# A change to a kernel

A Trainium2 kernel in raw Bass. Each change is traced through the code before it is run; then its result is given, and at the end why.

## The inputs

The reference program's inputs, by name, type and shape:

~~~text
dense_ctx: float32 [512, 16]
ids: int32 [512, 32]
tbl_0: float32 [1250, 32]
tbl_1: float32 [125000, 32]
tbl_2: float32 [125000, 32]
tbl_3: float32 [125000, 32]
tbl_4: float32 [12500, 32]
tbl_5: float32 [12500, 32]
tbl_6: float32 [1250, 32]
tbl_7: float32 [1250, 32]
tbl_8: float32 [125000, 32]
tbl_9: float32 [12500, 32]
tbl_10: float32 [12500, 32]
tbl_11: float32 [125000, 32]
tbl_12: float32 [12500, 32]
tbl_13: float32 [1000, 32]
tbl_14: float32 [125000, 32]
tbl_15: float32 [1000, 32]
tbl_16: float32 [12500, 32]
tbl_17: float32 [125000, 32]
tbl_18: float32 [1000, 32]
tbl_19: float32 [12500, 32]
tbl_20: float32 [1000, 32]
tbl_21: float32 [1000, 32]
tbl_22: float32 [1000, 32]
tbl_23: float32 [1000, 32]
tbl_24: float32 [1250, 32]
tbl_25: float32 [1000, 32]
tbl_26: float32 [1250, 32]
tbl_27: float32 [1000, 32]
tbl_28: float32 [1000, 32]
tbl_29: float32 [1000, 32]
tbl_30: float32 [1250, 32]
tbl_31: float32 [1250, 32]
W_top1: float32 [272, 512]
b_top1: float32 [512]
W_top2: float32 [512, 256]
b_top2: float32 [256]
W_top3: float32 [256, 1]
L0_rec_filter_0: float32 [1, 1024, 128]
L0_rec_filter_1: float32 [1, 4096, 128]
~~~

## The kernel

This version passes the check below.

~~~python
from contextlib import ExitStack
import numpy as np
import concourse.bass as bass
from concourse import mybir
F32 = mybir.dt.float32
F32R = mybir.dt.float32r
I32 = mybir.dt.int32
U32 = mybir.dt.uint32
ALU = mybir.AluOpType
ACT = mybir.ActivationFunctionType
AX = mybir.AxisListType
B, F, D, N, DENSE = 512, 32, 32, 128, 16
TOP1, TOP2 = 512, 256
P = 128
BT = P // D
TILES = B // BT
TG = 4
GROUPS = TILES // TG
COLS = TG * P
KP = 5
SH = P // F
BANK = 512
HB = BANK // N
NK = F // HB
RING = 6
SLOTS = 3
BUFS = 3
LASTK = KP - 1
WHOLE = 2
SPLIT = KP - WHOLE
WARM_UP = 22
W1_LOADS = 4
ACT_BANKS = ((0, 1, 3, 5, 6),) * TG
DVE_BANKS = tuple(tuple(k for k in range(NK) if k not in a) for a in ACT_BANKS)
FOLD = F // 4
HALVES = 2
def signals(banks, g, u, k):
    if k < 0:
        g, u, k = (g, u - 1, k + NK) if u else (g.plus(-1), TG - 1, k + NK)
    return g.times(sum(map(len, banks)), sum(map(len, banks[:u])) + sum(x <= k for x in banks[u]))
class Group:
    def __init__(self, i, r):
        self.i, self.r = (i if 0 <= r < SLOTS else i + r // SLOTS), r % SLOTS
    def plus(self, n):
        return Group(self.i, self.r + n)
    def times(self, k, add=0):
        return self.i * (SLOTS * k) + (self.r * k + add)
    def uses(self, k):
        return self.i * k + k
def wait(engine, semaphore, value):
    if not isinstance(value, int) or value > 0:
        engine.wait_ge(semaphore, value)
def over_groups(engine, body):
    body(Group(0, 0), 0)
    body(Group(0, 1), 1)
    loops = (GROUPS - 2) // SLOTS - 1
    with engine.Fori(0, loops) as i:
        for r in range(2, 2 + SLOTS):
            body(Group(i, r), None)
    for g in range(2 + SLOTS * loops, GROUPS):
        body(Group(g // SLOTS, g % SLOTS), g)
LAST = Group((GROUPS - 1) // SLOTS, (GROUPS - 1) % SLOTS)
def tower(nc, ids, bounds, copy_of, table, dense_t, w0a, w0b, w1, wt1, bt1, wt2, bt2, wt3, y):
    ctx = ExitStack()
    with ctx:
        def sb(name, shape, dt=F32):
            return ctx.enter_context(nc.sbuf_tensor(name, shape, dt))
        def sem(name):
            return ctx.enter_context(nc.semaphore(name))
        et = nc.dram_tensor("et_scratch", [2 * F, B * D], F32, kind="Internal").ap()
        ids_sb = sb("ids_sb", [P, TILES], I32)
        idf = sb("idf", [P, TILES])
        neg = sb("neg", [P, TILES])
        bounds_sb = sb("bounds_sb", [P, 3])
        rows = sb("rows", [P, TILES], U32)
        rows_now = sb("rows_now", [P, SLOTS, TG], U32)
        gat = sb("gat", [P, SLOTS, TG * D])
        es = sb("es", [P, SLOTS, TG, F])
        first = sb("first", [P, COLS])
        second = sb("second", [P, KP, COLS])
        z = sb("z", [P, KP, COLS])
        z_hi = sb("z_hi", [P, KP, COLS], F32R)
        z_lo = sb("z_lo", [P, KP, COLS], F32R)
        copy_sb = sb("copy_sb", [P, 2])
        c = sb("c", [P, COLS])
        c_hi = sb("c_hi", [P, SLOTS, COLS], F32R)
        c_lo = sb("c_lo", [P, SLOTS, COLS], F32R)
        w0_sum = sb("w0_sum", [P, KP, N])
        w0_hi = sb("w0_hi", [P, KP, N], F32R)
        w0_lo = sb("w0_lo", [P, KP, N], F32R)
        w1_hi = sb("w1_hi", [P, F, N], F32R)
        w1_lo = sb("w1_lo", [P, F, N], F32R)
        prod = sb("prod", [P, BUFS, F // 2, N, 2])
        csum = sb("csum", [P, N, 2])
        c1 = sb("c1", [P, 2, N])
        ones_b = sb("ones_b", [P, BT])
        h0 = sb("h0", [P, B])
        hd = sb("hd", [DENSE, B])
        wt1_sb = sb("wt1_sb", [P, 2, TOP1])
        wt1_d = sb("wt1_d", [DENSE, TOP1])
        bt1_sb = sb("bt1_sb", [P, TOP1 // P])
        wt2_sb = sb("wt2_sb", [P, TOP1 // P, TOP2])
        bt2_sb = sb("bt2_sb", [P, TOP2 // P])
        wt3_sb = sb("wt3_sb", [P, TOP2 // P])
        y_sb = sb("y_sb", [1, B])
        w1_raw, w0_raw = (prod[:, b, :, :, :].rearrange("p a n t -> p (a n t)").rearrange("p (h n) -> p h n", n=N)
                          for b in range(2))
        w0a_sb = w0_raw[:, 0:KP, :]
        w0b_sb = w0_raw[:, KP:2 * KP, :]
        a1 = z[:, 0:4, :]
        a1_hi, a1_lo = (x[:, 0:TOP1 // P * HB, :].rearrange("p (k h) n -> p k (h n)", h=HB) for x in (w1_hi, w1_lo))
        a2 = second[:, 0:2, :]
        wt2_hi, wt2_lo = (x[:, 0:2, :].rearrange("p a (k n) -> p (a k) n", n=TOP2) for x in (z_hi, z_lo))
        wt1_hi, wt1_lo = z_hi[:, 2, :], z_lo[:, 2, :]
        h1_hi, h1_lo = z_hi[:, 3, :], z_lo[:, 3, :]
        ps_y = ctx.enter_context(nc.psum_tensor("ps_y", [P, RING, BANK], F32))
        ps_c = ctx.enter_context(nc.psum_tensor("ps_c", [P, COLS], F32))
        ps_h1 = ctx.enter_context(nc.psum_tensor("ps_h1", [P, B], F32))
        ids_in = sem("ids_in")
        w0_in = sem("w0_in")
        w1_in = [sem(f"w1_in{n}") for n in range(W1_LOADS)]
        top_in = sem("top_in")
        rows_step = sem("rows_step")
        w_ready = sem("w_ready")
        w1_hi_ready = sem("w1_hi_ready")
        w0_step = sem("w0_step")
        ones_zeroed = sem("ones_zeroed")
        csum_zeroed = sem("csum_zeroed")
        rows_staged = sem("rows_staged")
        pool_passed = sem("pool_passed")
        sp_passed = sem("sp_passed")
        gathered = [sem(f"gathered{s}") for s in range(SLOTS)]
        et_written = sem("et_written")
        pairs_in = [sem(f"pairs_in{k}") for k in range(KP)]
        es_ready = sem("es_ready")
        z_ready = sem("z_ready")
        z_hi_ready = sem("z_hi_ready")
        z_lo_ready = sem("z_lo_ready")
        l0_done = sem("l0_done")
        c_ready = sem("c_ready")
        c_hi_ready = sem("c_hi_ready")
        c_lo_ready = sem("c_lo_ready")
        first_c_hi = sem("first_c_hi")
        first_c = sem("first_c")
        first_c_lo = sem("first_c_lo")
        h0_done = sem("h0_done")
        y_ready = sem("y_ready")
        act_scaled = sem("act_scaled")
        dve_scaled = sem("dve_scaled")
        folded = sem("folded")
        reduced = sem("reduced")
        c1_ready = sem("c1_ready")
        h1_done = sem("h1_done")
        h1_hi_ready = sem("h1_hi_ready")
        h1_lo_ready = sem("h1_lo_ready")
        top_hi_ready = sem("top_hi_ready")
        top_lo_ready = sem("top_lo_ready")
        a1_hi_ready = sem("a1_hi_ready")
        a1_ready = sem("a1_ready")
        a1_lo_ready = sem("a1_lo_ready")
        mm_top = sem("mm_top")
        act_top = sem("act_top")
        y_out = sem("y_out")
        block = ctx.enter_context(nc.Block())
        def buffer_of(g, u):
            return (TG * g.r + u) % BUFS
        def before(g, u, n=1):
            return (g, u - n) if u >= n else (g.plus(-1), u + TG - n)
        def bank_of(g, u, k):
            return (NK * (TG * g.r + u) + k) % RING
        free = [ps_y[:, bank_of(LAST, TG - 1, k), :] for k in range(NK - RING, NK)]
        ps_a1, ps_a2 = free[:TOP1 // P], free[TOP1 // P:]
        @block.sync
        def _(sp):
            sp.dma_start(ids_sb[:, :], ids).then_inc(ids_in, 16)
            sp.dma_start(bounds_sb[:, :], bounds).then_inc(ids_in, 16)
            sp.dma_start(w0a_sb, w0a).then_inc(w0_in, 16)
            sp.dma_start(w0b_sb, w0b).then_inc(w0_in, 16)
            sp.dma_start(copy_sb[:, :], copy_of).then_inc(w0_in, 16)
            for n in range(W1_LOADS):
                fields = slice(n * F // W1_LOADS, (n + 1) * F // W1_LOADS)
                sp.dma_start(w1_raw[:, fields, :], w1[:, fields, :]).then_inc(w1_in[n], 16)
            def pairs(g):
                cols = g.times(COLS)
                sp.wait_ge(gathered[g.r], g.uses(16 * TG))
                sp.sem_inc(sp_passed, 1)
                for copy in range(2):
                    here = et[copy * F:(copy + 1) * F, bass.ds(cols, COLS)].rearrange("f (b c) -> b f c", b=BT)
                    sp.dma_start(here, gat[:, g.r, :]).then_inc(et_written, 16)
                sp.wait_ge(et_written, g.times(32, 32))
                sp.sem_inc(sp_passed, 1)
                wait(sp, z_ready, g.times(KP))
                sp.sem_inc(sp_passed, 1)
                row = B * D
                lead = et[0:1, bass.ds(cols, COLS)]
                def shifted(rows_on, step):
                    return bass.AP(tensor=lead.tensor, offset=lead.offset + rows_on * row,
                                   ap=[[row, F], [step, SH], [1, COLS]])
                sp.dma_start(first[:, :], shifted(0, 0)).then_inc(pairs_in[0], 16)
                for k in range(KP):
                    sp.dma_start(second[:, k, :], shifted(SH * k, row if k < LASTK else 0)).then_inc(pairs_in[k], 16)
            pairs(Group(0, 0))
            for g in range(1, SLOTS):
                pairs(Group(0, g))
            sp.dma_start(wt1_sb[:, :, :], wt1[0:2 * P, :].rearrange("(k p) n -> p k n", p=P)).then_inc(top_in, 16)
            sp.dma_start(wt1_d[:, :], wt1[2 * P:2 * P + DENSE, :]).then_inc(top_in, 16)
            sp.dma_start(wt2_sb[:, :, :], wt2.rearrange("(k p) n -> p k n", p=P)).then_inc(top_in, 16)
            sp.dma_start(wt3_sb[:, :], wt3).then_inc(top_in, 16)
            sp.dma_start(bt1_sb[:, :], bt1).then_inc(top_in, 16)
            sp.dma_start(bt2_sb[:, :], bt2).then_inc(top_in, 16)
            sp.dma_start(hd[:, :], dense_t).then_inc(top_in, 16)
            def body(g, number):
                if number is None or number + SLOTS < GROUPS:
                    pairs(g.plus(SLOTS))
            over_groups(sp, body)
            sp.wait_ge(act_top, 3)
            sp.dma_start(y, y_sb[:, :]).then_inc(y_out, 16)
            sp.wait_ge(y_out, 16)
        @block.gpsimd
        def _(pool):
            def gather(g, tiles):
                if 0 in tiles:
                    stage(g)
                for u in tiles:
                    pool.indirect_dma_start(
                        out=gat[:, g.r, u * D:(u + 1) * D], out_offset=None, in_=table,
                        in_offset=bass.IndirectOffsetOnAxis(ap=rows_now[:, g.r, u:u + 1], axis=0),
                    ).then_inc(gathered[g.r], 16)
            def stage(g):
                if not isinstance(g.i, int) or g.i > 0:
                    pool.wait_ge(es_ready, g.times(1, 1 - SLOTS))
                    pool.wait_ge(et_written, g.times(32, 32 * (1 - SLOTS)))
                nc.gpsimd.tensor_copy(rows_now[:, g.r, :], rows[:, bass.ds(g.times(TG), TG)]).then_inc(rows_staged, 1)
                pool.wait_ge(rows_staged, g.times(1, 1))
                pool.sem_inc(pool_passed, 1)
            def split_z(g, k):
                pool.wait_ge(z_hi_ready, g.times(SPLIT, k + 1 - WHOLE))
                wait(pool, l0_done, g.times(1))
                nc.gpsimd.tensor_tensor(z_lo[:, k, :], z[:, k, :], z_hi[:, k, :].bitcast(F32),
                                        ALU.subtract).then_inc(z_lo_ready, 1)
            def multiply(g, k):
                pool.wait_ge(pairs_in[k], g.times(32, 32) if k == 0 else g.times(16, 16))
                if k < WHOLE:
                    wait(pool, l0_done, g.times(1))
                else:
                    wait(pool, z_lo_ready, g.times(SPLIT, k + 1 - KP))
                nc.gpsimd.tensor_tensor(z[:, k, :], first[:, :], second[:, k, :], ALU.mult).then_inc(z_ready, 1)
            def fold(g, u):
                last_bank = 2 * FOLD // HB - 1
                pool.wait_ge(act_scaled, signals(ACT_BANKS, g, u, last_bank))
                pool.wait_ge(dve_scaled, signals(DVE_BANKS, g, u, last_bank))
                buf = buffer_of(g, u)
                low, high = prod[:, buf, 0:FOLD // 2, :, :], prod[:, buf, FOLD // 2:FOLD, :, :]
                nc.gpsimd.tensor_tensor(high, high, low, ALU.add).then_inc(folded, 1)
            pool.wait_ge(rows_step, 5)
            for g in range(SLOTS):
                gather(Group(0, g), range(TG))
            Z_AT_FIRST = {0: ((1, 0), (1, 1), (1, 2)), 1: ((1, 3), (1, 4)), 3: ((2, 0),)}
            Z_LO_AT_FIRST = {1: (2,), 2: (3, 4)}
            Z_AT = {0: ((1, 1), (1, 2), (1, 3)), 1: ((1, 4),), 3: ((2, 0),)}
            Z_LO_AT = {1: (2, 3), 2: (4,)}
            def body(g, number):
                more = number is None or number + 1 < GROUPS
                for u in range(TG):
                    products = (Z_AT_FIRST if number == 0 else Z_AT).get(u, ())
                    splits = (Z_LO_AT_FIRST if number == 0 else Z_LO_AT).get(u, ()) if more else ()
                    for n in range(max(len(products), len(splits))):
                        if n < len(products) and (number is None or number + products[n][0] < GROUPS):
                            multiply(g.plus(products[n][0]), products[n][1])
                        if n < len(splits):
                            split_z(g.plus(1), splits[n])
                    if u >= 2 and (number is None or number + SLOTS < GROUPS):
                        gather(g.plus(SLOTS), ((0, 1), (2, 3))[u - 2])
                    fold(g, u)
                    if number == GROUPS - 1 and u >= 2:
                        low, whole, high = ((wt2_lo, wt2_sb[:, :, :], wt2_hi), (wt1_lo, wt1_sb[:, 1, :], wt1_hi))[u - 2]
                        pool.wait_ge(top_hi_ready, u - 1)
                        nc.gpsimd.tensor_tensor(low, whole, high.bitcast(F32), ALU.subtract).then_inc(top_lo_ready, 1)
            over_groups(pool, body)
        @block.scalar
        def _(act):
            def split_z(g, k):
                act.wait_ge(z_ready, g.times(KP, k + 1))
                wait(act, l0_done, g.times(1))
                nc.scalar.activation(z_hi[:, k, :], z[:, k, :], ACT.Copy,
                                     scale=copy_sb[:, 0:1] if k == LASTK else 1.0).then_inc(z_hi_ready, 1)
            def rectify(g, tiles=slice(0, TG), hi_ready=c_hi_ready, ready=c_ready):
                act.wait_ge(l0_done, g.times(1, 1))
                cols = slice(tiles.start * P, tiles.stop * P)
                nc.scalar.activation(c_hi[:, g.r, cols], ps_c[:, cols], ACT.Relu).then_inc(hi_ready, 1)
                wait(act, h0_done, g.times(1))
                nc.scalar.activation(c[:, cols], ps_c[:, cols], ACT.Relu).then_inc(ready, 1)
            def rectify_hi(g):
                act.wait_ge(l0_done, g.times(1, 1))
                nc.scalar.activation(c_hi[:, g.r, :], ps_c[:, :], ACT.Relu).then_inc(c_hi_ready, 1)
            def rectify_whole(g):
                act.wait_ge(c_lo_ready, g.times(1, 1))
                act.wait_ge(h0_done, g.times(1))
                nc.scalar.activation(c[:, :], ps_c[:, :], ACT.Relu).then_inc(c_ready, 1)
            def scale(g, u, k):
                if k == ACT_BANKS[u][0]:
                    if u == 0:
                        act.wait_ge(es_ready, g.times(1, 1))
                    wait(act, reduced, g.times(TG * HALVES, (u + 1 - BUFS) * HALVES))
                act.wait_ge(y_ready, g.times(TG * NK, u * NK + k + 1))
                for j in range(HB):
                    h = HB * k + j
                    last = nc.scalar.activation(prod[:, buffer_of(g, u), h // 2, :, h % 2],
                                                ps_y[:, bank_of(g, u, k), j * N:(j + 1) * N], ACT.Copy,
                                                scale=es[:, g.r, u, h:h + 1])
                last.then_inc(act_scaled, 1)
            for k in range(NK):
                act.wait_ge(w1_in[k * W1_LOADS // NK], 16)
                nc.scalar.activation(w1_hi[:, k * HB:(k + 1) * HB, :], w1_raw[:, k * HB:(k + 1) * HB, :],
                                     ACT.Copy).then_inc(w1_hi_ready, 1)
            for k in range(WHOLE, KP):
                if k == LASTK:
                    act.wait_ge(w0_in, 48)
                split_z(Group(0, 0), k)
            rectify(Group(0, 0), slice(0, 1), first_c_hi, first_c)
            rectify(Group(0, 0), slice(1, TG))
            act.wait_ge(w_ready, 3)
            def body(g, number):
                more = number is None or number + 1 < GROUPS
                for u in range(TG):
                    for k in range(NK):
                        if k in ACT_BANKS[u]:
                            scale(g, u, k)
                        for (n, chunk), at in (Z_HI_AT_FIRST if number == 0 else Z_HI_AT).items():
                            if at == (u, k) and (number is None or number + n < GROUPS):
                                split_z(g.plus(n), chunk)
                        if more and (u, k) == (3, 1):
                            rectify_hi(g.plus(1))
                        if more and (u, k) == (3, 6):
                            rectify_whole(g.plus(1))
            Z_HI_AT_FIRST = {(1, 2): (0, 7), (1, 3): (1, 1), (1, 4): (1, 5)}
            Z_HI_AT = {(1, 2): (0, 4), (1, 3): (0, 6), (1, 4): (1, 5)}
            over_groups(act, body)
            for tiles in (range(TILES - 2), range(TILES - 2, TILES)):
                act.wait_ge(h1_done, tiles.stop)
                cols = slice(BT * tiles.start, BT * tiles.stop)
                nc.scalar.activation(h1_hi[:, cols], ps_h1[:, cols], ACT.Copy).then_inc(h1_hi_ready, 1)
            act.wait_ge(top_in, 7 * 16)
            for j in range(TOP1 // P):
                act.wait_ge(mm_top, j + 1)
                nc.scalar.activation(a1_hi[:, j, :], ps_a1[j], ACT.Relu, bias=bt1_sb[:, j:j + 1]).then_inc(a1_hi_ready, 1)
                nc.scalar.activation(a1[:, j, :], ps_a1[j], ACT.Relu, bias=bt1_sb[:, j:j + 1]).then_inc(a1_ready, 1)
            for j in range(TOP2 // P):
                act.wait_ge(mm_top, 5 + j)
                nc.scalar.activation(a2[:, j, :], ps_a2[j], ACT.Relu, bias=bt2_sb[:, j:j + 1]).then_inc(act_top, 1)
            act.wait_ge(mm_top, 7)
            nc.scalar.activation(y_sb[:, :], ps_c[0:1, :], ACT.Copy).then_inc(act_top, 1)
        @block.vector
        def _(dve):
            dve.wait_ge(ids_in, 32)
            nc.vector.tensor_copy(idf[:, :], ids_sb[:, :]).then_inc(rows_step, 1)
            dve.wait_ge(rows_step, 1)
            nc.vector.tensor_scalar(neg[:, :], idf[:, :], 0.0, bounds_sb[:, 1:2], ALU.is_lt, ALU.mult).then_inc(rows_step, 1)
            dve.wait_ge(rows_step, 2)
            nc.vector.tensor_tensor(idf[:, :], idf[:, :], neg[:, :], ALU.add).then_inc(rows_step, 1)
            dve.wait_ge(rows_step, 3)
            nc.vector.tensor_scalar(neg[:, :], idf[:, :], 0.0, bounds_sb[:, 0:1], ALU.max, ALU.min).then_inc(rows_step, 1)
            dve.wait_ge(rows_step, 4)
            nc.vector.tensor_scalar(rows[:, :], neg[:, :], bounds_sb[:, 2:3], None, ALU.add).then_inc(rows_step, 1)
            nc.vector.memset(csum[:, :, :], 0.0).then_inc(csum_zeroed, 1)
            dve.wait_ge(csum_zeroed, 1)
            nc.vector.memset(ones_b[:, :], 0.0).then_inc(ones_zeroed, 1)
            dve.wait_ge(ones_zeroed, 1)
            for b in range(BT):
                nc.vector.memset(ones_b[b * D:(b + 1) * D, b:b + 1], 1.0).then_inc(ones_zeroed, 1)
            dve.wait_ge(w0_in, 48)
            nc.vector.tensor_tensor(w0_sum[:, :, :], w0a_sb, w0b_sb, ALU.add).then_inc(w0_step, 1)
            dve.wait_ge(w0_step, 1)
            nc.vector.tensor_copy(w0_hi[:, :, :], w0_sum[:, :, :]).then_inc(w0_step, 1)
            dve.wait_ge(w0_step, 2)
            nc.vector.tensor_tensor(w0_lo[:, 0:LASTK, :], w0_sum[:, 0:LASTK, :], w0_hi[:, 0:LASTK, :].bitcast(F32),
                                    ALU.subtract).then_inc(w_ready, 1)
            nc.vector.scalar_tensor_tensor(out=w0_lo[:, LASTK, :], in0=w0_hi[:, LASTK, :].bitcast(F32), scalar=copy_sb[:, 1:2],
                                           in1=w0_sum[:, LASTK, :], op0=ALU.mult, op1=ALU.add).then_inc(w_ready, 1)
            def turn(g):
                dve.wait_ge(gathered[g.r], g.uses(16 * TG))
                nc.vector.transpose(es[:, g.r, :, :].rearrange("p u f -> p (u f)"), gat[:, g.r, :]).then_inc(es_ready, 1)
            def multiply(g, k):
                dve.wait_ge(pairs_in[k], g.times(32, 32) if k == 0 else g.times(16, 16))
                nc.vector.tensor_tensor(z[:, k, :], first[:, :], second[:, k, :], ALU.mult).then_inc(z_ready, 1)
            def split_c(g, tiles=slice(0, TG), ready=c_ready, lo_ready=c_lo_ready):
                dve.wait_ge(ready, g.times(1, 1))
                cols = slice(tiles.start * P, tiles.stop * P)
                nc.vector.tensor_tensor(c_lo[:, g.r, cols], c[:, cols], c_hi[:, g.r, cols].bitcast(F32),
                                        ALU.subtract).then_inc(lo_ready, 1)
            def rest_c(g):
                dve.wait_ge(c_hi_ready, g.times(1, 1))
                nc.vector.scalar_tensor_tensor(out=c_lo[:, g.r, :], in0=ps_c[:, :], scalar=0.0, in1=c_hi[:, g.r, :].bitcast(F32),
                                               op0=ALU.max, op1=ALU.subtract).then_inc(c_lo_ready, 1)
            def sum_h0(g):
                dve.wait_ge(c_ready, g.times(1, 1))
                nc.vector.tensor_reduce(
                    h0[:, bass.ds(g.times(TG * BT), TG * BT)], c[:, :].rearrange("p (t d) -> p t d", d=D),
                    AX.X, ALU.add).then_inc(h0_done, 1)
            def scale(g, u, k):
                if k == DVE_BANKS[u][0]:
                    if u == 0:
                        dve.wait_ge(es_ready, g.times(1, 1))
                    wait(dve, reduced, g.times(TG * HALVES, (u + 1 - BUFS) * HALVES))
                dve.wait_ge(y_ready, g.times(TG * NK, u * NK + k + 1))
                fields = slice(HB * k, HB * (k + 1))
                pairs = slice(HB // 2 * k, HB // 2 * (k + 1))
                nc.vector.tensor_tensor(
                    prod[:, buffer_of(g, u), pairs, :, :],
                    ps_y[:, bank_of(g, u, k), :].rearrange("p (a n t) -> p a n t", n=N, t=2),
                    es[:, g.r, u, fields].rearrange("p (a t) -> p a t", t=2).unsqueeze(2).to_broadcast([P, HB // 2, N, 2]),
                    ALU.mult).then_inc(dve_scaled, 1)
            def reduce(g, u, half):
                if half == 0:
                    dve.wait_ge(folded, g.times(TG, u + 1))
                    dve.wait_ge(act_scaled, signals(ACT_BANKS, g, u, NK - 1))
                    dve.wait_ge(dve_scaled, signals(DVE_BANKS, g, u, NK - 1))
                    wait(dve, c1_ready, g.times(TG, u))
                maps = slice(half * N // HALVES, (half + 1) * N // HALVES)
                nc.vector.tensor_reduce(csum[:, maps, 0], prod[:, buffer_of(g, u), FOLD // 2:F // 2, maps, :].rearrange("p a n t -> p n a t"),
                                        AX.XY, ALU.add).then_inc(reduced, 1)
            def rectify(g, u):
                dve.wait_ge(reduced, g.times(TG * HALVES, (u + 1) * HALVES))
                wait(dve, h1_done, g.times(TG, u - 1))
                nc.vector.tensor_reduce(c1[:, u % 2, :], csum[:, :, :], AX.X, ALU.max).then_inc(c1_ready, 1)
            for k in range(NK):
                dve.wait_ge(w1_hi_ready, k + 1)
                part = slice(k * HB, (k + 1) * HB)
                last = nc.vector.tensor_tensor(w1_lo[:, part, :], w1_raw[:, part, :],
                                               w1_hi[:, part, :].bitcast(F32), ALU.subtract)
            last.then_inc(w_ready, 1)
            turn(Group(0, 0))
            for k in range(KP):
                multiply(Group(0, 0), k)
            for k in range(WHOLE, KP):
                dve.wait_ge(z_hi_ready, k + 1 - WHOLE)
                nc.vector.tensor_tensor(z_lo[:, k, :], z[:, k, :], z_hi[:, k, :].bitcast(F32),
                                        ALU.subtract).then_inc(z_lo_ready, 1)
            split_c(Group(0, 0), slice(0, 1), first_c, first_c_lo)
            split_c(Group(0, 0), slice(1, TG))
            sum_h0(Group(0, 0))
            dve.wait_ge(z_lo_ready, SPLIT)
            dve.wait_ge(w_ready, 3)
            def round_top(out, whole):
                dve.wait_ge(top_in, 7 * 16)
                dve.wait_ge(l0_done, GROUPS)
                nc.vector.tensor_copy(out, whole).then_inc(top_hi_ready, 1)
            def body(g, number):
                more = number is None or number + 1 < GROUPS
                for u in range(TG):
                    for k in range(NK):
                        if k in DVE_BANKS[u]:
                            scale(g, u, k)
                        if k == 2 and not (number == 0 and u < 2):
                            reduce(*before(g, u, 2), 1)
                        if k == 4 and not (number == 0 and u < 2):
                            rectify(*before(g, u, 2))
                        if k == 6 and not (number == 0 and u == 0):
                            reduce(*before(g, u), 0)
                        if number != 0 and (u, k) == (0, 4):
                            sum_h0(g)
                        if number == GROUPS - 1 and (u, k) == (1, 3):
                            round_top(wt2_hi, wt2_sb[:, :, :])
                        if number == GROUPS - 1 and (u, k) == (2, 3):
                            round_top(wt1_hi, wt1_sb[:, 1, :])
                        if more and (u, k) == (2, 3):
                            turn(g.plus(1))
                        if more and (u, k) == (3, 3):
                            rest_c(g.plus(1))
            over_groups(dve, body)
            reduce(LAST, TG - 2, 1)
            rectify(LAST, TG - 2)
            for half in range(HALVES):
                reduce(LAST, TG - 1, half)
            rectify(LAST, TG - 1)
            dve.wait_ge(h1_hi_ready, 2)
            nc.vector.tensor_tensor(h1_lo, ps_h1[:, :], h1_hi.bitcast(F32), ALU.subtract).then_inc(h1_lo_ready, 1)
            for j in range(TOP1 // P):
                dve.wait_ge(a1_ready, j + 1)
                nc.vector.tensor_tensor(a1_lo[:, j, :], a1[:, j, :], a1_hi[:, j, :].bitcast(F32),
                                        ALU.subtract).then_inc(a1_lo_ready, 1)
        @block.tensor
        def _(pe):
            def layer0(g, k):
                if k == 0:
                    wait(pe, c_ready, g.times(1))
                if k < WHOLE:
                    pe.wait_ge(z_ready, g.times(KP, k + 1))
                    nc.tensor.matmul(ps_c[:, :], w0_sum[:, k, :], z[:, k, :].rearrange("p (b u d) -> p u b d", u=TG, b=BT),
                                     start=(k == 0), stop=False)
                    return
                pe.wait_ge(z_lo_ready, g.times(SPLIT, k + 1 - WHOLE))
                high, low = (x[:, k, :].rearrange("p (b u d) -> p u b d", u=TG, b=BT) for x in (z_hi, z_lo))
                if k == LASTK:
                    nc.tensor.matmul(ps_c[:, :], w0_lo[:, k, :], low, start=False, stop=True).then_inc(l0_done, 1)
                    return
                nc.tensor.matmul(ps_c[:, :], w0_hi[:, k, :], high, start=(k == 0), stop=False)
                nc.tensor.matmul(ps_c[:, :], w0_lo[:, k, :], high, start=False, stop=False)
                nc.tensor.matmul(ps_c[:, :], w0_hi[:, k, :], low, start=False, stop=False)
            def layer1(g, u, k, number):
                if number is None or number > 0 or NK * u + k >= RING:
                    wait(pe, act_scaled, signals(ACT_BANKS, g, u, k - RING))
                    wait(pe, dve_scaled, signals(DVE_BANKS, g, u, k - RING))
                out = ps_y[:, bank_of(g, u, k), :]
                hi, lo = (x[:, g.r, u * P:(u + 1) * P] for x in (c_hi, c_lo))
                w_hi, w_lo = (x[:, k * HB:(k + 1) * HB, :].rearrange("p h n -> p (h n)") for x in (w1_hi, w1_lo))
                nc.tensor.matmul(out, hi, w_hi, start=True, stop=False)
                nc.tensor.matmul(out, hi, w_lo, start=False, stop=False)
                if number == 0 and u == 0 and k == 0:
                    pe.wait_ge(first_c_lo, 1)
                elif k == 0 and u == (1 if number == 0 else 0):
                    pe.wait_ge(c_lo_ready, g.times(1, 1))
                nc.tensor.matmul(out, lo, w_hi, start=False, stop=True).then_inc(y_ready, 1)
            def sum_h1(g, u):
                pe.wait_ge(c1_ready, g.times(TG, u + 1))
                nc.tensor.matmul(ps_h1[:, bass.ds(g.times(TG * BT, u * BT), BT)], c1[:, u % 2, :], ones_b[:, :],
                                 start=True, stop=True).then_inc(h1_done, 1)
            pe.wait_ge(ones_zeroed, 1 + BT)
            pe.wait_ge(w_ready, 2)
            pe.wait_ge(es_ready, 1)
            for n in range(WARM_UP):
                nc.tensor.matmul(ps_y[:, 0, :], w0_hi[:, 0, :], w0_hi[:, 0:BANK // N, :].rearrange("p k n -> p (k n)"),
                                 start=True, stop=True)
            for k in range(KP):
                layer0(Group(0, 0), k)
            pe.wait_ge(w_ready, 3)
            Z_USED_AT_FIRST = ((1, 1), (1, 4), (2, 2), (2, 5), (2, 7))
            Z_USED_AT = ((0, 6), (1, 2), (1, 6), (2, 2), (2, 6))
            def body(g, number):
                more = number is None or number + 1 < GROUPS
                z_used_at = Z_USED_AT_FIRST if number == 0 else Z_USED_AT
                for u in range(TG):
                    if number == 0 and u == 0:
                        pe.wait_ge(first_c_hi, 1)
                    elif u == (1 if number == 0 else 0):
                        pe.wait_ge(c_hi_ready, g.times(1, 1))
                    for k in range(NK):
                        layer1(g, u, k, number)
                        if more and (u, k) in z_used_at:
                            layer0(g.plus(1), z_used_at.index((u, k)))
                        if k == 3 and not (number == 0 and u < 3):
                            sum_h1(*before(g, u, 3))
            over_groups(pe, body)
            sum_h1(LAST, TG - 3)
            pe.wait_ge(top_in, 7 * 16)
            pe.wait_ge(h0_done, GROUPS)
            for j in range(TOP1 // P):
                pe.wait_ge(act_scaled, signals(ACT_BANKS, LAST, TG - 1, NK - RING + j))
                pe.wait_ge(dve_scaled, signals(DVE_BANKS, LAST, TG - 1, NK - RING + j))
                cols = slice(j * P, (j + 1) * P)
                nc.tensor.matmul(ps_a1[j], wt1_sb[:, 0, cols], h0[:, :], start=True, stop=False)
                nc.tensor.matmul(ps_a1[j], wt1_d[:, cols], hd[:, :], start=False, stop=False)
            pe.wait_ge(h1_hi_ready, 1)
            sum_h1(LAST, TG - 2)
            sum_h1(LAST, TG - 1)
            pe.wait_ge(top_lo_ready, 2)
            pe.wait_ge(h1_hi_ready, 2)
            for j in range(TOP1 // P):
                nc.tensor.matmul(ps_a1[j], wt1_hi[:, j * P:(j + 1) * P], h1_hi, start=False, stop=False)
                nc.tensor.matmul(ps_a1[j], wt1_lo[:, j * P:(j + 1) * P], h1_hi, start=False, stop=False)
            pe.wait_ge(h1_lo_ready, 1)
            for j in range(TOP1 // P):
                nc.tensor.matmul(ps_a1[j], wt1_hi[:, j * P:(j + 1) * P], h1_lo, start=False, stop=True).then_inc(mm_top, 1)
            for k in range(TOP1 // P):
                pe.wait_ge(a1_hi_ready, k + 1)
                for j in range(TOP2 // P):
                    cols = slice(j * P, (j + 1) * P)
                    nc.tensor.matmul(ps_a2[j], wt2_hi[:, k, cols], a1_hi[:, k, :], start=(k == 0), stop=False)
                    nc.tensor.matmul(ps_a2[j], wt2_lo[:, k, cols], a1_hi[:, k, :], start=False, stop=False)
                pe.wait_ge(a1_lo_ready, k + 1)
                for j in range(TOP2 // P):
                    last = nc.tensor.matmul(ps_a2[j], wt2_hi[:, k, j * P:(j + 1) * P], a1_lo[:, k, :],
                                            start=False, stop=(k == TOP1 // P - 1))
                    if k == TOP1 // P - 1:
                        last.then_inc(mm_top, 1)
            for k in range(TOP2 // P):
                pe.wait_ge(act_top, k + 1)
                last = nc.tensor.matmul(ps_c[0:1, :], wt3_sb[:, k:k + 1], a2[:, k, :],
                                        start=(k == 0), stop=(k == TOP2 // P - 1))
            last.then_inc(mm_top, 1)
def filters_by_bank(w1):
    w = w1.reshape(NK, HB, N, N).transpose(2, 0, 1, 3)
    out = np.empty((N, NK, HB * N), w1.dtype)
    for k in range(NK):
        bank = w[:, k]
        if k in DVE_BANKS[0]:
            bank = bank.reshape(N, HB // 2, 2, N).transpose(0, 1, 3, 2)
        out[:, k] = bank.reshape(N, HB * N)
    return out.reshape(N, F, N)
def pair_rows():
    a = np.full((F, SH, KP), F * F)
    b = np.full((F, SH, KP), F * F)
    for k in range(KP):
        for s in range(SH):
            dist = SH * k + (s if k < LASTK else 0)
            if k == LASTK and s == SH - 1:
                continue
            for h in range(F):
                m = (h + dist) % F
                if dist < F // 2 or (dist == F // 2 and h < F // 2):
                    a[h, s, k] = F * h + m
                    if dist:
                        b[h, s, k] = F * m + h
    return a.reshape(P, KP), b.reshape(P, KP)
def kernel(**inputs):
    import concourse.bacc as bacc
    from concourse.bass_utils import run_bass_kernel_spmd
    x = {name: np.asarray(a) for name, a in inputs.items()}
    tables = [x[f"tbl_{f}"] for f in range(F)]
    counts = np.array([t.shape[0] for t in tables])
    bases = np.cumsum(counts) - counts
    rows_a, rows_b = pair_rows()
    w0 = np.concatenate([x["L0_rec_filter_0"][0], np.zeros((1, N), np.float32)])
    arrays = {
        "ids": np.ascontiguousarray(x["ids"].reshape(TILES, BT, F).transpose(1, 2, 0).reshape(P, TILES)),
        "bounds": np.tile(np.stack([counts - 1, counts, bases], 1).astype(np.float32), (BT, 1)),
        "copy_of": np.tile(np.array([[0, 0], [1, 0], [0, -1], [0, 0]], np.float32), (F, 1)),
        "table": np.concatenate(tables),
        "dense_t": np.ascontiguousarray(x["dense_ctx"].T),
        "w0a": w0[rows_a],
        "w0b": w0[rows_b],
        "w1": filters_by_bank(x["L0_rec_filter_1"][0]),
        "wt1": x["W_top1"],
        "bt1": np.ascontiguousarray(x["b_top1"].reshape(TOP1 // P, P).T),
        "wt2": x["W_top2"],
        "bt2": np.ascontiguousarray(x["b_top2"].reshape(TOP2 // P, P).T),
        "wt3": np.ascontiguousarray(x["W_top3"].reshape(TOP2 // P, P).T),
    }
    nc = bacc.Bacc("TRN2", target_bir_lowering=False, num_devices=1)
    args = [nc.dram_tensor(n, a.shape, mybir.dt.from_np(a.dtype), kind="ExternalInput").ap() for n, a in arrays.items()]
    y = nc.dram_tensor("y", (1, B), F32, kind="ExternalOutput").ap()
    tower(nc, *args, y)
    r = run_bass_kernel_spmd(nc, [arrays], core_ids=[0])
    return r.results[0]["y"].reshape(B, 1)
~~~

## The check

Each version is built for the chip and then run in the instruction-level simulator with its race detector on. The run must end, and the outputs must be finite and agree with the reference within bounds. A version can fail by a data race, a semaphore race, a deadlock, NaN or inf, wrong values, a read of memory that it has not written, or a refusal by the build. The simulator fills memory that was never written with NaN and refuses most reads of bytes that still belong to an earlier tile.

## Change 1, to the kernel above

~~~diff
--- before.py
+++ after.py
@@ -11,6 +11,9 @@
 AX = mybir.AxisListType
 B, F, D, N, DENSE = 512, 32, 32, 128, 16
 TOP1, TOP2 = 512, 256
+STACK = 64 + DENSE + 1
+TOP_LOADS = 6
+KEEP_WARM = 10
 P = 128
 BT = P // D
 TILES = B // BT
@@ -60,7 +63,7 @@
     for g in range(2 + SLOTS * loops, GROUPS):
         body(Group(g // SLOTS, g % SLOTS), g)
 LAST = Group((GROUPS - 1) // SLOTS, (GROUPS - 1) % SLOTS)
-def tower(nc, ids, bounds, copy_of, table, dense_t, w0a, w0b, w1, wt1, bt1, wt2, bt2, wt3, y):
+def tower(nc, ids, bounds, copy_of, table, dense_x, dense_w, w0a, w0b, w1, wt1, wt2, bt2, wt3, y):
     ctx = ExitStack()
     with ctx:
         def sb(name, shape, dt=F32):
@@ -95,10 +98,16 @@
         c1 = sb("c1", [P, 2, N])
         ones_b = sb("ones_b", [P, BT])
         h0 = sb("h0", [P, B])
-        hd = sb("hd", [DENSE, B])
+        dense_x_sb = sb("dense_x_sb", [STACK, B])
+        dense_w_sb = sb("dense_w_sb", [STACK, TOP1])
+        dense_x_r = sb("dense_x_r", [STACK, B], F32R)
+        dense_w_r = sb("dense_w_r", [STACK, TOP1], F32R)
+        h0_hi = sb("h0_hi", [P, B], F32R)
+        h0_lo = sb("h0_lo", [P, B], F32R)
+        h1 = sb("h1", [P, B])
         wt1_sb = sb("wt1_sb", [P, 2, TOP1])
-        wt1_d = sb("wt1_d", [DENSE, TOP1])
-        bt1_sb = sb("bt1_sb", [P, TOP1 // P])
+        wt1_hi = sb("wt1_hi", [P, 2, TOP1], F32R)
+        wt1_lo = sb("wt1_lo", [P, 2, TOP1], F32R)
         wt2_sb = sb("wt2_sb", [P, TOP1 // P, TOP2])
         bt2_sb = sb("bt2_sb", [P, TOP2 // P])
         wt3_sb = sb("wt3_sb", [P, TOP2 // P])
@@ -107,11 +116,9 @@
                           for b in range(2))
         w0a_sb = w0_raw[:, 0:KP, :]
         w0b_sb = w0_raw[:, KP:2 * KP, :]
-        a1 = z[:, 0:4, :]
         a1_hi, a1_lo = (x[:, 0:TOP1 // P * HB, :].rearrange("p (k h) n -> p k (h n)", h=HB) for x in (w1_hi, w1_lo))
         a2 = second[:, 0:2, :]
         wt2_hi, wt2_lo = (x[:, 0:2, :].rearrange("p a (k n) -> p (a k) n", n=TOP2) for x in (z_hi, z_lo))
-        wt1_hi, wt1_lo = z_hi[:, 2, :], z_lo[:, 2, :]
         h1_hi, h1_lo = z_hi[:, 3, :], z_lo[:, 3, :]
         ps_y = ctx.enter_context(nc.psum_tensor("ps_y", [P, RING, BANK], F32))
         ps_c = ctx.enter_context(nc.psum_tensor("ps_c", [P, COLS], F32))
@@ -152,11 +159,13 @@
         c1_ready = sem("c1_ready")
         h1_done = sem("h1_done")
         h1_hi_ready = sem("h1_hi_ready")
+        h1_ready = sem("h1_ready")
+        stacked_rest = sem("stacked_rest")
         h1_lo_ready = sem("h1_lo_ready")
+        last_h1_lo = sem("last_h1_lo")
         top_hi_ready = sem("top_hi_ready")
         top_lo_ready = sem("top_lo_ready")
         a1_hi_ready = sem("a1_hi_ready")
-        a1_ready = sem("a1_ready")
         a1_lo_ready = sem("a1_lo_ready")
         mm_top = sem("mm_top")
         act_top = sem("act_top")
@@ -170,6 +179,7 @@
             return (NK * (TG * g.r + u) + k) % RING
         free = [ps_y[:, bank_of(LAST, TG - 1, k), :] for k in range(NK - RING, NK)]
         ps_a1, ps_a2 = free[:TOP1 // P], free[TOP1 // P:]
+        early, late = slice(0, BT * (TILES - 2)), slice(BT * (TILES - 2), B)
         @block.sync
         def _(sp):
             sp.dma_start(ids_sb[:, :], ids).then_inc(ids_in, 16)
@@ -203,12 +213,11 @@
             for g in range(1, SLOTS):
                 pairs(Group(0, g))
             sp.dma_start(wt1_sb[:, :, :], wt1[0:2 * P, :].rearrange("(k p) n -> p k n", p=P)).then_inc(top_in, 16)
-            sp.dma_start(wt1_d[:, :], wt1[2 * P:2 * P + DENSE, :]).then_inc(top_in, 16)
+            sp.dma_start(dense_w_sb[:, :], dense_w).then_inc(top_in, 16)
             sp.dma_start(wt2_sb[:, :, :], wt2.rearrange("(k p) n -> p k n", p=P)).then_inc(top_in, 16)
             sp.dma_start(wt3_sb[:, :], wt3).then_inc(top_in, 16)
-            sp.dma_start(bt1_sb[:, :], bt1).then_inc(top_in, 16)
             sp.dma_start(bt2_sb[:, :], bt2).then_inc(top_in, 16)
-            sp.dma_start(hd[:, :], dense_t).then_inc(top_in, 16)
+            sp.dma_start(dense_x_sb[:, :], dense_x).then_inc(top_in, 16)
             def body(g, number):
                 if number is None or number + SLOTS < GROUPS:
                     pairs(g.plus(SLOTS))
@@ -272,11 +281,18 @@
                     if u >= 2 and (number is None or number + SLOTS < GROUPS):
                         gather(g.plus(SLOTS), ((0, 1), (2, 3))[u - 2])
                     fold(g, u)
-                    if number == GROUPS - 1 and u >= 2:
-                        low, whole, high = ((wt2_lo, wt2_sb[:, :, :], wt2_hi), (wt1_lo, wt1_sb[:, 1, :], wt1_hi))[u - 2]
-                        pool.wait_ge(top_hi_ready, u - 1)
-                        nc.gpsimd.tensor_tensor(low, whole, high.bitcast(F32), ALU.subtract).then_inc(top_lo_ready, 1)
+                    if number == GROUPS - 1:
+                        for n in ((0,), (1,), (2,), ())[u]:
+                            low, whole, high = remainders[n]
+                            pool.wait_ge(top_hi_ready, (1, 2, 5)[n])
+                            nc.gpsimd.tensor_tensor(low, whole, high.bitcast(F32), ALU.subtract).then_inc(top_lo_ready, 1)
+            remainders = ((wt2_lo, wt2_sb[:, :, :], wt2_hi), (wt1_lo[:, :, :], wt1_sb[:, :, :], wt1_hi[:, :, :]),
+                          (h0_lo[:, :], h0[:, :], h0_hi[:, :]))
             over_groups(pool, body)
+            pool.wait_ge(h1_ready, 1)
+            pool.wait_ge(h1_hi_ready, 1)
+            nc.gpsimd.tensor_tensor(h1_lo[:, early], h1[:, early], h1_hi[:, early].bitcast(F32),
+                                    ALU.subtract).then_inc(h1_lo_ready, 1)
         @block.scalar
         def _(act):
             def split_z(g, k):
@@ -297,6 +313,8 @@
                 act.wait_ge(c_lo_ready, g.times(1, 1))
                 act.wait_ge(h0_done, g.times(1))
                 nc.scalar.activation(c[:, :], ps_c[:, :], ACT.Relu).then_inc(c_ready, 1)
+            def round_top(out, whole):
+                nc.scalar.activation(out, whole, ACT.Copy).then_inc(top_hi_ready, 1)
             def scale(g, u, k):
                 if k == ACT_BANKS[u][0]:
                     if u == 0:
@@ -329,6 +347,19 @@
                         for (n, chunk), at in (Z_HI_AT_FIRST if number == 0 else Z_HI_AT).items():
                             if at == (u, k) and (number is None or number + n < GROUPS):
                                 split_z(g.plus(n), chunk)
+                        if number == GROUPS - 1 and (u, k) == (0, 4):
+                            act.wait_ge(top_in, TOP_LOADS * 16)
+                            act.wait_ge(l0_done, GROUPS)
+                            round_top(wt2_hi, wt2_sb[:, :, :])
+                        if number == GROUPS - 1 and (u, k) == (1, 1):
+                            round_top(wt1_hi[:, :, :], wt1_sb[:, :, :])
+                        if number == GROUPS - 1 and (u, k) == (1, 5):
+                            round_top(dense_x_r[:, :], dense_x_sb[:, :])
+                        if number == GROUPS - 1 and (u, k) == (2, 1):
+                            round_top(dense_w_r[:, :], dense_w_sb[:, :])
+                        if number == GROUPS - 1 and (u, k) == (2, 4):
+                            act.wait_ge(h0_done, GROUPS)
+                            round_top(h0_hi[:, :], h0[:, :])
                         if more and (u, k) == (3, 1):
                             rectify_hi(g.plus(1))
                         if more and (u, k) == (3, 6):
@@ -336,15 +367,14 @@
             Z_HI_AT_FIRST = {(1, 2): (0, 7), (1, 3): (1, 1), (1, 4): (1, 5)}
             Z_HI_AT = {(1, 2): (0, 4), (1, 3): (0, 6), (1, 4): (1, 5)}
             over_groups(act, body)
-            for tiles in (range(TILES - 2), range(TILES - 2, TILES)):
-                act.wait_ge(h1_done, tiles.stop)
-                cols = slice(BT * tiles.start, BT * tiles.stop)
-                nc.scalar.activation(h1_hi[:, cols], ps_h1[:, cols], ACT.Copy).then_inc(h1_hi_ready, 1)
-            act.wait_ge(top_in, 7 * 16)
+            act.wait_ge(h1_done, TILES - 2)
+            nc.scalar.activation(h1_hi[:, early], ps_h1[:, early], ACT.Copy).then_inc(h1_hi_ready, 1)
+            nc.scalar.activation(h1[:, early], ps_h1[:, early], ACT.Copy).then_inc(h1_ready, 1)
+            act.wait_ge(h1_done, TILES)
+            nc.scalar.activation(h1_hi[:, late], ps_h1[:, late], ACT.Copy).then_inc(h1_hi_ready, 1)
             for j in range(TOP1 // P):
                 act.wait_ge(mm_top, j + 1)
-                nc.scalar.activation(a1_hi[:, j, :], ps_a1[j], ACT.Relu, bias=bt1_sb[:, j:j + 1]).then_inc(a1_hi_ready, 1)
-                nc.scalar.activation(a1[:, j, :], ps_a1[j], ACT.Relu, bias=bt1_sb[:, j:j + 1]).then_inc(a1_ready, 1)
+                nc.scalar.activation(a1_hi[:, j, :], ps_a1[j], ACT.Relu).then_inc(a1_hi_ready, 1)
             for j in range(TOP2 // P):
                 act.wait_ge(mm_top, 5 + j)
                 nc.scalar.activation(a2[:, j, :], ps_a2[j], ACT.Relu, bias=bt2_sb[:, j:j + 1]).then_inc(act_top, 1)
@@ -441,10 +471,10 @@
             sum_h0(Group(0, 0))
             dve.wait_ge(z_lo_ready, SPLIT)
             dve.wait_ge(w_ready, 3)
-            def round_top(out, whole):
-                dve.wait_ge(top_in, 7 * 16)
-                dve.wait_ge(l0_done, GROUPS)
-                nc.vector.tensor_copy(out, whole).then_inc(top_hi_ready, 1)
+            def stack_rest(rounded, whole, at, rows):
+                dve.wait_ge(top_hi_ready, at)
+                nc.vector.tensor_tensor(rounded[rows, :], whole[rows, :], rounded[rows, :].bitcast(F32),
+                                        ALU.subtract).then_inc(stacked_rest, 1)
             def body(g, number):
                 more = number is None or number + 1 < GROUPS
                 for u in range(TG):
@@ -459,10 +489,10 @@
                             reduce(*before(g, u), 0)
                         if number != 0 and (u, k) == (0, 4):
                             sum_h0(g)
-                        if number == GROUPS - 1 and (u, k) == (1, 3):
-                            round_top(wt2_hi, wt2_sb[:, :, :])
                         if number == GROUPS - 1 and (u, k) == (2, 3):
-                            round_top(wt1_hi, wt1_sb[:, 1, :])
+                            stack_rest(dense_x_r, dense_x_sb, 3, slice(32, 32 + DENSE))
+                        if number == GROUPS - 1 and (u, k) == (3, 1):
+                            stack_rest(dense_w_r, dense_w_sb, 4, slice(64, STACK))
                         if more and (u, k) == (2, 3):
                             turn(g.plus(1))
                         if more and (u, k) == (3, 3):
@@ -474,11 +504,12 @@
                 reduce(LAST, TG - 1, half)
             rectify(LAST, TG - 1)
             dve.wait_ge(h1_hi_ready, 2)
-            nc.vector.tensor_tensor(h1_lo, ps_h1[:, :], h1_hi.bitcast(F32), ALU.subtract).then_inc(h1_lo_ready, 1)
+            nc.vector.tensor_tensor(h1_lo[:, late], ps_h1[:, late], h1_hi[:, late].bitcast(F32),
+                                    ALU.subtract).then_inc(last_h1_lo, 1)
             for j in range(TOP1 // P):
-                dve.wait_ge(a1_ready, j + 1)
-                nc.vector.tensor_tensor(a1_lo[:, j, :], a1[:, j, :], a1_hi[:, j, :].bitcast(F32),
-                                        ALU.subtract).then_inc(a1_lo_ready, 1)
+                dve.wait_ge(a1_hi_ready, j + 1)
+                nc.vector.scalar_tensor_tensor(out=a1_lo[:, j, :], in0=ps_a1[j], scalar=0.0, in1=a1_hi[:, j, :].bitcast(F32),
+                                               op0=ALU.max, op1=ALU.subtract).then_inc(a1_lo_ready, 1)
         @block.tensor
         def _(pe):
             def layer0(g, k):
@@ -542,25 +573,39 @@
                             sum_h1(*before(g, u, 3))
             over_groups(pe, body)
             sum_h1(LAST, TG - 3)
-            pe.wait_ge(top_in, 7 * 16)
-            pe.wait_ge(h0_done, GROUPS)
+            pe.wait_ge(top_lo_ready, 3)
+            pe.wait_ge(stacked_rest, 2)
             for j in range(TOP1 // P):
                 pe.wait_ge(act_scaled, signals(ACT_BANKS, LAST, TG - 1, NK - RING + j))
                 pe.wait_ge(dve_scaled, signals(DVE_BANKS, LAST, TG - 1, NK - RING + j))
                 cols = slice(j * P, (j + 1) * P)
-                nc.tensor.matmul(ps_a1[j], wt1_sb[:, 0, cols], h0[:, :], start=True, stop=False)
-                nc.tensor.matmul(ps_a1[j], wt1_d[:, cols], hd[:, :], start=False, stop=False)
+                nc.tensor.matmul(ps_a1[j], dense_w_r[:, cols], dense_x_r[:, :], start=True, stop=False)
+                nc.tensor.matmul(ps_a1[j], wt1_hi[:, 0, cols], h0_hi[:, :], start=False, stop=False)
+                nc.tensor.matmul(ps_a1[j], wt1_lo[:, 0, cols], h0_hi[:, :], start=False, stop=False)
+                nc.tensor.matmul(ps_a1[j], wt1_hi[:, 0, cols], h0_lo[:, :], start=False, stop=False)
+            def add_h1(j, columns, weights, values, stop):
+                return nc.tensor.matmul(ps_a1[j][:, columns], weights[:, 1, j * P:(j + 1) * P], values[:, columns],
+                                        start=False, stop=stop)
             pe.wait_ge(h1_hi_ready, 1)
+            for j in range(TOP1 // P):
+                add_h1(j, early, wt1_hi, h1_hi, False)
+                add_h1(j, early, wt1_lo, h1_hi, False)
+            pe.wait_ge(h1_lo_ready, 1)
+            for j in range(TOP1 // P):
+                add_h1(j, early, wt1_hi, h1_lo, False)
+            pe.wait_ge(act_scaled, signals(ACT_BANKS, LAST, TG - 1, 6))
+            for n in range(KEEP_WARM):
+                nc.tensor.matmul(ps_a2[0], wt1_hi[:, 0, 0:P], wt1_hi[:, 1, :], start=True, stop=True)
             sum_h1(LAST, TG - 2)
             sum_h1(LAST, TG - 1)
-            pe.wait_ge(top_lo_ready, 2)
+            pe.wait_ge(dve_scaled, signals(DVE_BANKS, LAST, TG - 1, NK - 1))
             pe.wait_ge(h1_hi_ready, 2)
             for j in range(TOP1 // P):
-                nc.tensor.matmul(ps_a1[j], wt1_hi[:, j * P:(j + 1) * P], h1_hi, start=False, stop=False)
-                nc.tensor.matmul(ps_a1[j], wt1_lo[:, j * P:(j + 1) * P], h1_hi, start=False, stop=False)
-            pe.wait_ge(h1_lo_ready, 1)
+                add_h1(j, late, wt1_hi, h1_hi, False)
+                add_h1(j, late, wt1_lo, h1_hi, False)
+            pe.wait_ge(last_h1_lo, 1)
             for j in range(TOP1 // P):
-                nc.tensor.matmul(ps_a1[j], wt1_hi[:, j * P:(j + 1) * P], h1_lo, start=False, stop=True).then_inc(mm_top, 1)
+                add_h1(j, late, wt1_hi, h1_lo, True).then_inc(mm_top, 1)
             for k in range(TOP1 // P):
                 pe.wait_ge(a1_hi_ready, k + 1)
                 for j in range(TOP2 // P):
@@ -602,6 +647,13 @@
                     if dist:
                         b[h, s, k] = F * m + h
     return a.reshape(P, KP), b.reshape(P, KP)
+def stacked(rows, last):
+    out = np.zeros((STACK, rows.shape[1]), np.float32)
+    for at in (0, 32, 64):
+        out[at:at + DENSE] = rows
+    for at in (0, 64):
+        out[at + DENSE] = last
+    return out
 def kernel(**inputs):
     import concourse.bacc as bacc
     from concourse.bass_utils import run_bass_kernel_spmd
@@ -616,12 +668,12 @@
         "bounds": np.tile(np.stack([counts - 1, counts, bases], 1).astype(np.float32), (BT, 1)),
         "copy_of": np.tile(np.array([[0, 0], [1, 0], [0, -1], [0, 0]], np.float32), (F, 1)),
         "table": np.concatenate(tables),
-        "dense_t": np.ascontiguousarray(x["dense_ctx"].T),
+        "dense_x": stacked(x["dense_ctx"].T, np.ones((1, B), np.float32)),
+        "dense_w": stacked(x["W_top1"][2 * P:], x["b_top1"][None, :]),
         "w0a": w0[rows_a],
         "w0b": w0[rows_b],
         "w1": filters_by_bank(x["L0_rec_filter_1"][0]),
         "wt1": x["W_top1"],
-        "bt1": np.ascontiguousarray(x["b_top1"].reshape(TOP1 // P, P).T),
         "wt2": x["W_top2"],
         "bt2": np.ascontiguousarray(x["b_top2"].reshape(TOP2 // P, P).T),
         "wt3": np.ascontiguousarray(x["W_top3"].reshape(TOP2 // P, P).T),
~~~

### Trace

1. The diff, hunk by hunk.
- Constants: `STACK` = 64+16+1 = 81, `TOP_LOADS` = 6, `KEEP_WARM` = 10.
- `tower` signature: `dense_t` and `bt1` go, `dense_x` and `dense_w` arrive.
- SBUF: `hd`, `wt1_d`, `bt1_sb` go. `dense_x_sb/_r`, `dense_w_sb/_r`, `h0_hi/_lo`, `h1`, full `wt1_hi/_lo` arrive. The alias `a1` and the aliases of `z_hi[2]`, `z_lo[2]` go.
- Semaphores: `h1_ready`, `stacked_rest`, `last_h1_lo` added, `a1_ready` removed.
- `early` = columns 0:504, `late` = 504:512.
- SP: six top loads.
- Pool: three remainders in the last group, then `h1_lo[:, early]`.
- ACT: five `round_top` calls, early and late `h1`, no `bt1_sb` bias.
- DVE: two `stack_rest`, late `h1_lo`, `a1_lo` from PSUM.
- PE: stacked dense matmul, split products, early/late `add_h1`, warm matmuls into `ps_a2[0]`.
- Host: `stacked`, new arrays.

2. Does the space fit? Old buffers that remain, through `ones_b`, come to 154,196 bytes per partition. `h0` 2,048, four dense tiles 8,192, `h0_hi/_lo` 4,096, `h1` 2,048, `wt1_sb` 4,096, `wt1_hi/_lo` 8,192, `wt2_sb` 4,096, small ones 16 and `y_sb` 2,048 bring about 189,028. The Trainium skill's SBUF page gives about 208 KiB usable, 212,992 bytes, so more than 20 KiB remains.

3. Host order. The dictionary yields ids, bounds, copy_of, table, dense_x, dense_w, w0a, w0b, w1, wt1, wt2, bt2, wt3; the signature has the same order. `out[at + DENSE] = last` assigns (1, n) into a row of n, which numpy broadcasts. Shapes are [81, 512] on both sides.

4. Is the stacked product right? x rows 0-15, 32-47, 64-79 hold dense values and rows 16, 80 ones; w has the same rows with bias in 16 and 80. After rounding, `slice(32, 48)` of x becomes x minus x_hi and `slice(64, 81)` of w becomes w minus w_hi, bias included. The sum is x_hi·w_hi + b_hi + x_lo·w_hi + x_hi·w_lo + b_lo. Gap rows 17-31 and 48-63 are zeros from `np.zeros`. The bias reaches every column, so dropping `bias=bt1_sb` is sound.

5. `stack_rest` operands: both inputs and the output start at partition 32 (16 rows) or 64 (17 rows), same quadrant, so the DVE page's two-quadrant hazard does not apply. The output coincides exactly with in1, fp32, with no shifted overlap. It waits `top_hi_ready` 3 and 4.

6. The counts of `top_hi_ready`. ACT in the last group: (0,4) wt2 gives 1, (1,1) wt1 gives 2, (1,5) dense x gives 3, (2,1) dense w gives 4, (2,4) h0 gives 5. Pool waits 1, 2, 5; DVE waits 3, 4. These match, and only ACT increments it. `top_in` 96 equals six loads: wt1, dense_w, wt2, wt3, bt2, dense_x.

7. Are the targets free? `wt2_hi` is `z_hi[:, 0:2]`; `split_z` runs only for chunks 2-4, so these are unused. `h1_hi` is `z_hi[:, 3]`; ACT has waited `l0_done` 32, the last layer-0 read. Pool's `h1_lo` write follows `h1_hi_ready`, which follows that. DVE lost its own `l0_done` wait, but its `h1_lo` write waits `h1_hi_ready` 2, from ACT after the same wait.

8. PE lost `top_in` and `h0_done`. Does it still read DMA'd data safely? `wt3_sb` is read directly in the final matmul. The chain is ACT `top_in` 96, `top_hi_ready`, Pool, `top_lo_ready` 3, PE. `ps_c` reuse needs the last `ps_c` readers finished: ACT waits `h0_done` 32 before `h0_hi`, and `top_hi_ready` 5 carries that through Pool. Both close.

9. Can the last group cycle? GROUPS = 32, so `number` 31 is reached in the unrolled tail. Pool after `fold(LAST,0)` waits for ACT (0,4), which needs `l0_done` 32 from group 30's body. DVE at (2,3) waits for ACT (1,5), whose `y_ready` needs PE to reuse the bank of (0,7), already scaled by DVE. DVE at (3,1) waits for ACT (2,1), needing the bank of (1,3). ACT at (2,4) waits `h0_done` 32, from DVE (0,4). Pool's wait for 5 follows `fold(LAST,2)`, which needs banks through 3 only. Every edge points backwards in the tile order.

10. The tail. PE runs `sum_h1(LAST, 1)`, bringing `h1_done` to 126. ACT's `h1_done` wait of TILES-2 = 126 is met; it writes `h1_hi` and `h1` early, Pool writes `h1_lo` early, PE adds early and only then runs `sum_h1(LAST, 2)` and `(LAST, 3)`. DVE's two last `rectify` calls wait `h1_done` 125 and 126, both already posted. ACT late waits 128, DVE late waits `h1_hi_ready` 2, PE waits `last_h1_lo`. No cycle.

11. Could PE write `ps_h1` while ACT reads it? Disjoint columns would not help: the PSUM page makes a collision a matter of bank and quadrant. PE passes `pe.wait_ge(h1_lo_ready, 1)` before its next `sum_h1`; Pool posted that after `h1_ready` 1, the second ACT read. Both reads are complete. DVE's late read follows ACT's late read and PE writes that bank no more.

12. The warm matmuls write `ps_a2[0]`, the bank of k = 6. Its consumer is ACT (6 is in `ACT_BANKS`), and PE waits `signals(ACT_BANKS, LAST, 3, 6)`. Weights `wt1_hi` are complete by step 6. The later `start=(k == 0)` matmul overwrites the whole bank, so no warm value survives. Bank k = 7 is guarded by the added `dve_scaled` wait.

13. Accumulation in `ps_a1[j]`: the dense matmul with `start=True` covers all 512 columns of all partitions, so the bits are set; later column slices add. No other `start` touches those four banks. Early columns get no `stop=True`; by the PSUM page `last_mm` has no observable effect on hardware, so there the value is complete.

14. `a1_lo`: DVE reads one PSUM operand and one SBUF operand, which is legal. It waits `a1_hi_ready` j+1, after ACT's read of that bank; ACT goes on in another bank and PE in `ps_a2`. max(x,0) minus a1_hi is the remainder. `a1_lo` aliases `w1_lo`, whose last PE read precedes `mm_top`, which ACT awaited.

15. Partial products: h0 has hi·hi, lo·hi, hi·lo; h1 has the same three for early and for late. 504 + 8 = 512 columns. Nothing is counted twice. Pool operands are all SBUF.

16. Forecast. No fault was found. The riskiest new access is PE's `sum_h1(LAST, 2)` into the `ps_h1` bank after ACT's early reads; `pe.wait_ge(h1_lo_ready, 1)` with Pool's `h1_ready` wait closes it. A small doubt remains over how strictly the check treats column-sliced accumulation groups. The version is expected to pass.

Verdict before the run: it passes the check (chance of passing: 90 in 100).

### Result

The version passed the check. It also gave the right result on a Trainium2 chip.

## Why change 1 passed

A near version failed with a data race:

~~~text
RaceCondition: Serialization hazard (Pool instruction with Q7 core 2 reading SBUF partitions 32-47 then Pool instruction with Q7 core 0 reading SBUF partitions 32-47): the earlier instruction is Pool instruction #542 and engine Pool is only synchronized with Pool instructions through #538 when the current instruction issues; two Q7 cores both reading, or both writing, the same 16 SBUF partitions at the same time can corrupt data and hang the Pool engine (seen on trn2 hardware). Make the Pool engine wait for the earlier instruction's completion before it issues the current one.
Earlier instruction:
[cut]
~~~

From that version to this one (the hunks that bear on the fault; one other is left out):

~~~diff
--- before.py
+++ after.py
@@ -282,12 +283,9 @@
                     fold(g, u)
                     if number == GROUPS - 1:
-                        for n in ((0,), (1,), (2, 3, 4), ())[u]:
+                        for n in ((0,), (1,), (2,), ())[u]:
                             low, whole, high = remainders[n]
-                            pool.wait_ge(top_hi_ready, n + 1)
+                            pool.wait_ge(top_hi_ready, (1, 2, 5)[n])
                             nc.gpsimd.tensor_tensor(low, whole, high.bitcast(F32), ALU.subtract).then_inc(top_lo_ready, 1)
-            low_x, low_w = slice(32, 32 + DENSE), slice(64, STACK)
             remainders = ((wt2_lo, wt2_sb[:, :, :], wt2_hi), (wt1_lo[:, :, :], wt1_sb[:, :, :], wt1_hi[:, :, :]),
-                          (dense_x_r[low_x, :], dense_x_sb[low_x, :], dense_x_r[low_x, :]),
-                          (dense_w_r[low_w, :], dense_w_sb[low_w, :], dense_w_r[low_w, :]),
                           (h0_lo[:, :], h0[:, :], h0_hi[:, :]))
             over_groups(pool, body)
@@ -474,4 +472,8 @@
             dve.wait_ge(z_lo_ready, SPLIT)
             dve.wait_ge(w_ready, 3)
+            def stack_rest(rounded, whole, at, rows):
+                dve.wait_ge(top_hi_ready, at)
+                nc.vector.tensor_tensor(rounded[rows, :], whole[rows, :], rounded[rows, :].bitcast(F32),
+                                        ALU.subtract).then_inc(stacked_rest, 1)
             def body(g, number):
                 more = number is None or number + 1 < GROUPS
@@ -488,4 +490,8 @@
                         if number != 0 and (u, k) == (0, 4):
                             sum_h0(g)
+                        if number == GROUPS - 1 and (u, k) == (2, 3):
+                            stack_rest(dense_x_r, dense_x_sb, 3, slice(32, 32 + DENSE))
+                        if number == GROUPS - 1 and (u, k) == (3, 1):
+                            stack_rest(dense_w_r, dense_w_sb, 4, slice(64, STACK))
                         if more and (u, k) == (2, 3):
                             turn(g.plus(1))
@@ -568,5 +574,6 @@
             over_groups(pe, body)
             sum_h1(LAST, TG - 3)
-            pe.wait_ge(top_lo_ready, len(("wt2", "wt1", "dense_x", "dense_w", "h0")))
+            pe.wait_ge(top_lo_ready, 3)
+            pe.wait_ge(stacked_rest, 2)
             for j in range(TOP1 // P):
                 pe.wait_ge(act_scaled, signals(ACT_BANKS, LAST, TG - 1, NK - RING + j))
~~~

The place that could most easily have broken is the subtraction on partial partition ranges, `slice(32, 32 + DENSE)` and `slice(64, STACK)`. This version issues both on VectorE, through `stack_rest`, ordered by `dve.wait_ge(top_hi_ready, at)` and collected by `pe.wait_ge(stacked_rest, 2)`.

The near version had them on Pool, as `dense_x_r[low_x, :]` and `dense_w_r[low_w, :]`. Q7 cores are counted from the operand's start partition (a settled fact), so at start 32 core 0 takes partitions 32-47. In a full-height operand core 2 takes them. The message names that pair: core 2 reading 32-47, then core 0 reading 32-47. The later instruction is likely the `dense_x` remainder; the earlier, #542, is likely a nearby full-height Pool subtraction or `fold`. The near version's `pool.wait_ge(top_hi_ready, n + 1)` waits for ScalarE, not for the earlier Pool instruction, hence "only synchronized with Pool instructions through #538".

The rule that Pool must wait for the earlier instruction's completion comes from the message. The Trainium skill's GPSIMD page supports it: consecutive Pool instructions are no barrier between cores. In the passing version the Pool elementwise operands, `fold`, the three `remainders` and `h1_lo[:, early]` among them, all start at partition 0, so each core keeps the same 16 partitions.

The trace in hindsight. The forecast was right. Recounted: 154,196 + 34,832 = 189,028 bytes; `top_hi_ready` values 1, 2, 5 for Pool and 3, 4 for VectorE; 31·4 + 2 = 126 for `h1_done`; the bank waits in step 9, (0,7) and (1,3).

The gap is an omission. Step 15 checks Pool only with "Pool operands are all SBUF", and step 5 tests the partition-32 and partition-64 operands only for VectorE. No step asks which Q7 core serves which partitions, the risk the near version met. Steps 9 to 12 decided the pass on real ordering risks. The doubt in step 16 over column-sliced accumulation groups is settled: build, simulator and chip accepted them.

To carry over. When a change adds a Pool compute instruction whose operand starts at a nonzero partition, check that Pool waits for the completion of earlier Pool instructions that serve the same 16 partitions from another core, both reading or both writing; a wait on a different engine's semaphore need not cover them.
